# A small Pool memset with its own semaphore ahead of each key/value gather in the edge stage

A Trainium2 kernel in raw Bass, reviewed for correctness before it was run.

## The reference

~~~python
import numpy as np
import jax
import jax.numpy as jnp
def _softmax(x, axis=-1):
    return jax.nn.softmax(x, axis=axis)
def _gelu(x):
    return jax.nn.gelu(x, approximate=True)
def _silu(x):
    return jax.nn.silu(x)
def _sigmoid(x):
    return jax.nn.sigmoid(x)
def _layernorm(x, axis=-1, eps=1e-05):
    m = jnp.mean(x, axis=axis, keepdims=True)
    v = jnp.var(x, axis=axis, keepdims=True)
    return (x - m) / jnp.sqrt(v + eps)
def _scatter_add(tgt, idx, src, axis=0):
    return tgt.at[idx].add(src)
def _segment_sum(src, seg, n):
    return jax.ops.segment_sum(src, seg, n)
kernel_name = 'mk_gnn_preln_d1_gnn_r8_7d2c9c'
def setup_inputs(seed: int=0):
    np.random.seed(seed)
    _w = jnp.asarray
    def _rec_inputs():
        import jax
        import jax.numpy as jnp
        _gk = jax.random.key(seed)
        x = -0.000202 + 1 * jax.random.normal(jax.random.fold_in(_gk, 1), (6250, 128), jnp.float32)
        src = jax.random.randint(jax.random.fold_in(_gk, 2), (100000,), 0, 6250, jnp.int32)
        dst = jnp.minimum((6250 * jax.random.uniform(jax.random.fold_in(_gk, 3), (100000,)) ** 2.0).astype(jnp.int32), 49999)
        _o = jnp.argsort(dst, stable=True)
        src = src[_o]
        dst = dst[_o]
        edge_type_8 = jax.random.randint(jax.random.fold_in(_gk, 12), (100000,), 0, 8, jnp.int32)
        node_type_8 = jax.random.randint(jax.random.fold_in(_gk, 13), (6250,), 0, 8, jnp.int32)
        return (x, src, dst, edge_type_8, node_type_8)
    x, src, dst, edge_type_8, node_type_8 = _rec_inputs()
    def _L0_gnn_setup():
        import jax, jax.numpy as jnp
        import numpy as np
        N = 6250
        E = 50000
        HID = 128
        H = 8
        HS = HID // H
        TN = 8
        R = 8
        L = 2
        OUT = 128
        EPS = 1e-05
        SQRT_D = float(np.sqrt(HS))
        def typed_linear(x, types, W):
            out = jnp.zeros((x.shape[0], W.shape[-1]), x.dtype)
            for t in range(W.shape[0]):
                out = out + jnp.where((types == t)[:, None], x @ W[t], 0.0)
            return out
        def rel_apply(h, etype, W):
            out = jnp.zeros_like(h)
            for r in range(W.shape[1]):
                out = out + jnp.where((etype == r)[:, None, None], jnp.einsum('ehi,hio->eho', h, W[:, r]), 0.0)
            return out
        def gt_layer(x, src, dst, ntype, etype, Wk, Wq, Wv, Wa, pri, Watt, Wmsg, skip, g, b):
            n = x.shape[0]
            k = typed_linear(x, ntype, Wk).reshape(n, H, HS)
            q = typed_linear(x, ntype, Wq).reshape(n, H, HS)
            v = typed_linear(x, ntype, Wv).reshape(n, H, HS)
            k_j, q_i, v_j = (k[src], q[dst], v[src])
            kw = rel_apply(k_j, etype, Watt)
            a = (kw * q_i).sum(-1) * pri[:, etype].T / SQRT_D
            amax = jax.ops.segment_max(a, dst, num_segments=n)
            ex = jnp.exp(a - amax[dst])
            den = jax.ops.segment_sum(ex, dst, num_segments=n)
            alpha = ex / (den[dst] + 1e-16)
            m = rel_apply(v_j, etype, Wmsg)
            agg = jax.ops.segment_sum(alpha[..., None] * m, dst, num_segments=n)
            out = jax.nn.silu(typed_linear(agg.reshape(n, HID), ntype, Wa))
            al = jax.nn.sigmoid(skip[ntype])[:, None]
            out = out * al + x * (1.0 - al)
            mu = out.mean(-1, keepdims=True)
            var = ((out - mu) ** 2).mean(-1, keepdims=True)
            return (out - mu) / jnp.sqrt(var + EPS) * g + b
        key = jax.random.key(seed)
        ks = jax.random.split(key, 12)
        s = 1.0 / np.sqrt(HID)
        sh = 1.0 / np.sqrt(HS)
        return {'x': jax.random.normal(ks[0], (N, HID), jnp.float32), 'edge_index': jax.random.randint(ks[1], (2, E), 0, N, dtype=jnp.int32), 'ntype': jax.random.randint(ks[2], (N,), 0, TN, dtype=jnp.int32), 'etype': jax.random.randint(ks[3], (E,), 0, R, dtype=jnp.int32), 'Wk': jax.random.normal(ks[4], (L, TN, HID, HID), jnp.float32) * s, 'Wq': jax.random.normal(ks[5], (L, TN, HID, HID), jnp.float32) * s, 'Wv': jax.random.normal(ks[6], (L, TN, HID, HID), jnp.float32) * s, 'Wa': jax.random.normal(ks[7], (L, TN, HID, HID), jnp.float32) * s, 'pri': jnp.ones((L, H, R), jnp.float32), 'Watt': jax.random.normal(ks[8], (L, H, R, HS, HS), jnp.float32) * sh, 'Wmsg': jax.random.normal(ks[9], (L, H, R, HS, HS), jnp.float32) * sh, 'skip': jnp.ones((L, TN), jnp.float32), 'ln_g': jnp.ones((L, HID), jnp.float32), 'ln_b': jnp.zeros((L, HID), jnp.float32), 'Wff': jax.random.normal(ks[10], (HID, OUT), jnp.float32) * s, 'bff': jnp.zeros((OUT,), jnp.float32)}
    _L0_gnn_all = _L0_gnn_setup()
    _L0_gnn_in = {k: v for k, v in _L0_gnn_all.items() if k in ('Wk', 'Wq', 'Wv', 'Wa', 'pri', 'Watt', 'Wmsg', 'skip', 'ln_g', 'ln_b', 'Wff', 'bff')}
    del _L0_gnn_all
    return {'x': x, 'src': src, 'dst': dst, 'edge_type_8': edge_type_8, 'node_type_8': node_type_8, 'L0_gnn_Wk': _L0_gnn_in['Wk'], 'L0_gnn_Wq': _L0_gnn_in['Wq'], 'L0_gnn_Wv': _L0_gnn_in['Wv'], 'L0_gnn_Wa': _L0_gnn_in['Wa'], 'L0_gnn_pri': _L0_gnn_in['pri'], 'L0_gnn_Watt': _L0_gnn_in['Watt'], 'L0_gnn_Wmsg': _L0_gnn_in['Wmsg'], 'L0_gnn_skip': _L0_gnn_in['skip'], 'L0_gnn_ln_g': _L0_gnn_in['ln_g'], 'L0_gnn_ln_b': _L0_gnn_in['ln_b'], 'L0_gnn_Wff': _L0_gnn_in['Wff'], 'L0_gnn_bff': _L0_gnn_in['bff']}
def reference(x, src, dst, edge_type_8, node_type_8, L0_gnn_Wk, L0_gnn_Wq, L0_gnn_Wv, L0_gnn_Wa, L0_gnn_pri, L0_gnn_Watt, L0_gnn_Wmsg, L0_gnn_skip, L0_gnn_ln_g, L0_gnn_ln_b, L0_gnn_Wff, L0_gnn_bff):
    import jax
    import jax.numpy as jnp
    def _L0_gnn_ref(x, edge_index, ntype, etype, Wk, Wq, Wv, Wa, pri, Watt, Wmsg, skip, ln_g, ln_b, Wff, bff):
        import jax, jax.numpy as jnp
        import numpy as np
        N = 6250
        E = 50000
        HID = 128
        H = 8
        HS = HID // H
        TN = 8
        R = 8
        L = 2
        OUT = 128
        EPS = 1e-05
        SQRT_D = float(np.sqrt(HS))
        def typed_linear(x, types, W):
            out = jnp.zeros((x.shape[0], W.shape[-1]), x.dtype)
            for t in range(W.shape[0]):
                out = out + jnp.where((types == t)[:, None], x @ W[t], 0.0)
            return out
        def rel_apply(h, etype, W):
            out = jnp.zeros_like(h)
            for r in range(W.shape[1]):
                out = out + jnp.where((etype == r)[:, None, None], jnp.einsum('ehi,hio->eho', h, W[:, r]), 0.0)
            return out
        def gt_layer(x, src, dst, ntype, etype, Wk, Wq, Wv, Wa, pri, Watt, Wmsg, skip, g, b):
            n = x.shape[0]
            k = typed_linear(x, ntype, Wk).reshape(n, H, HS)
            q = typed_linear(x, ntype, Wq).reshape(n, H, HS)
            v = typed_linear(x, ntype, Wv).reshape(n, H, HS)
            k_j, q_i, v_j = (k[src], q[dst], v[src])
            kw = rel_apply(k_j, etype, Watt)
            a = (kw * q_i).sum(-1) * pri[:, etype].T / SQRT_D
            amax = jax.ops.segment_max(a, dst, num_segments=n)
            ex = jnp.exp(a - amax[dst])
            den = jax.ops.segment_sum(ex, dst, num_segments=n)
            alpha = ex / (den[dst] + 1e-16)
            m = rel_apply(v_j, etype, Wmsg)
            agg = jax.ops.segment_sum(alpha[..., None] * m, dst, num_segments=n)
            out = jax.nn.silu(typed_linear(agg.reshape(n, HID), ntype, Wa))
            al = jax.nn.sigmoid(skip[ntype])[:, None]
            out = out * al + x * (1.0 - al)
            mu = out.mean(-1, keepdims=True)
            var = ((out - mu) ** 2).mean(-1, keepdims=True)
            return (out - mu) / jnp.sqrt(var + EPS) * g + b
        src, dst = (edge_index[0], edge_index[1])
        emb = x
        for l in range(L):
            emb = gt_layer(emb, src, dst, ntype, etype, Wk[l], Wq[l], Wv[l], Wa[l], pri[l], Watt[l], Wmsg[l], skip[l], ln_g[l], ln_b[l])
        return emb @ Wff + bff
    edge_index = jnp.stack([src, dst])
    h = jnp.maximum(_layernorm(x, axis=-1), 0.0)
    x = x + _L0_gnn_ref(h, edge_index, node_type_8, edge_type_8, L0_gnn_Wk, L0_gnn_Wq, L0_gnn_Wv, L0_gnn_Wa, L0_gnn_pri, L0_gnn_Watt, L0_gnn_Wmsg, L0_gnn_skip, L0_gnn_ln_g, L0_gnn_ln_b, L0_gnn_Wff, L0_gnn_bff)
    return x
_drawn_inputs = setup_inputs
def setup_inputs(seed=0):
    import zlib
    import numpy as np
    out = dict(_drawn_inputs(seed))
    spreads = {'L0_gnn_pri': (1.0, 0.2),
     'L0_gnn_skip': (1.0, 0.2),
     'L0_gnn_ln_g': (1.0, 0.2),
     'L0_gnn_ln_b': (0.0, 0.1),
     'L0_gnn_bff': (0.0, 0.1)}
    factors = {}
    for name, (base, spread) in spreads.items():
        noise = np.random.default_rng([zlib.crc32(name.encode()), seed]).standard_normal(out[name].shape)
        drawn = base * np.exp(spread * noise) if base else spread * noise
        out[name] = jnp.asarray(drawn.astype(out[name].dtype))
    for name, factor in factors.items():
        out[name] = (out[name] * factor).astype(out[name].dtype)
    return out
~~~

## The kernel before

This version passed the check below.

Parts that the change does not touch are left out, as marked.

~~~python
import concourse.bass as bass
from concourse import mybir
from contextlib import ExitStack
F32 = mybir.dt.float32
BF16 = mybir.dt.bfloat16
I32 = mybir.dt.int32
ALU = mybir.AluOpType
ACT = mybir.ActivationFunctionType
AX = mybir.AxisListType
P = 128
N = 6250
E = 100000
D = 128
H = 8
HS = D // H
TN = 8
R = 8
L = 2
NT = 50
NP = NT * P
TT = N // P + TN
AWAY = 1e6
G = 14
GH = G * H
B = 56
U = 3
T = B * G
EP = T * P
Q = 112
K7 = T // Q
W = K7 * P
NB = 16
BIG = 1e30
EPS = 1e-5
NOWHERE = 200
# ... lines 36 to 44 left out
def constants(nc, sb, sem, weights):
# ... lines 46 to 63 left out
    with nc.sbuf_tensor("iota_i", [P, P], I32) as iota_i, nc.Block() as block:
# ... lines 65 to 101 left out
def edge_lists(nc, c, sem, x, ntype, dst, src, etype, edge_dst, edge_key, unsorted, tab, scratch, weights):
    full = E // W
    rest = E - full * W
    EVEN = 96
    s = Signals(sem, "lists")
    with ExitStack() as st:
        sb = lambda n, sh, d=F32: st.enter_context(nc.sbuf_tensor(n, sh, d))
        pb = lambda n, sh: st.enter_context(nc.psum_tensor(n, sh, F32))
# ... lines 110 to 270 left out
def edge_sort(nc, c, sem, edge_dst, edge_key, unsorted, slots):
    s = Signals(sem, "sort")
    C1, C2 = 10, 6
    with ExitStack() as st:
        sb = lambda n, sh, d=F32: st.enter_context(nc.sbuf_tensor(f"s_{n}", sh, d))
# ... lines 276 to 281 left out
        ps = st.enter_context(nc.psum_tensor("s_ps", [P, P], F32))
        ps1 = st.enter_context(nc.psum_tensor("s_ps1", [P, 1], F32))
# ... lines 284 to 394 left out
def edge_tables(nc, c, sem, x, edge_dst, edge_key, tab, scratch):
    s = Signals(sem, "tables")
    with ExitStack() as st:
        sb = lambda n, sh, d=F32: st.enter_context(nc.sbuf_tensor(n, sh, d))
# ... lines 399 to 416 left out
        ps_t = [st.enter_context(nc.psum_tensor(f"e_ps_t{u}", [P, K7 + 1, P], F32)) for u in range(2)]
        ps_h = st.enter_context(nc.psum_tensor("e_ps_h", [P, NT], F32))
        ps_s = st.enter_context(nc.psum_tensor("e_ps_s", [P, 256], F32))
        ps_slot = st.enter_context(nc.psum_tensor("e_ps_slot", [P, 512], F32))
        LOADS = 2
        TL = TT // LOADS
        x_in = [s[f"x_in{n}"] for n in range(LOADS)]
        HALF = B // 2
# ... lines 425 to 583 left out
FLAG_STEPS = (10, 20, 30, 40)
def node_stage(nc, c, s, own, spent, l, tab, scratch, acc, weights, out):
    first, last = l == 0, l == L
    KV, NQ, AG = 3, 3, 8
    ABOUT = 4
    GROUPS = -(-NT // ABOUT)
    HALF_R = R * 2 * HS
# ... lines 591 to 595 left out
    with ExitStack() as st:
        sb = lambda n, sh, d=F32: st.enter_context(nc.sbuf_tensor(f"n{l}_{n}", sh, d))
        pb = lambda n, sh: st.enter_context(nc.psum_tensor(f"n{l}_{n}", sh, F32))
# ... lines 599 to 814 left out
                def root(k):
                    four = slice(4 * k, 4 * k + 4)
                    act.wait_ge(s["var"], k + 1)
                    a.activation(var[:, four], var[:, four], ACT.Sqrt).then_inc(s["root"], 1)
                def normed(i):
                    act.wait_ge(s["off"], i // 4 + 1)
                    a.activation(h[:, i, :], xr[:, i, 0:D], ACT.Relu, bias=off[:, i:i + 1], scale=rstd[:, i:i + 1]).then_inc(s["norm"], 1)
                def rows_turned(i):
                    act.wait_ge(s["turn"], i + 1)
                    if i >= 2:
                        act.wait_ge(s["y_ps" if last else "qkv"], i - 1)
                    if first:
                        ins = a.activation(ht[i % 2][:, :], ps_turn[:, 0:P], ACT.Copy)
                    else:
                        ins = a.activation(ht[i % 2][:, :], ps_turn[:, 0:P], ACT.Identity, bias=shift[:, 0:1], scale=gain[:, 0:1])
                    ins.then_inc(s["ht"], 1)
                def rows_out(i, q):
                    if q == 0:
                        act.wait_ge(s["rel"], i + 1)
                        if i >= KV:
                            act.wait_ge(kv_put[i % KV], count(kv_put, i, i // KV))
                    a.activation(kv[i % KV][:, :, :, q * 32:(q + 1) * 32].rearrange("p r a f -> p a r f"),
                                 wide[:, q, :].rearrange("p (a r f) -> p a r f", a=2, r=R), ACT.Copy).then_inc(s["kv_a"], 1)
                def projected(i):
                    act.wait_ge(s["qkv"], i + 1)
                    if i >= 2:
                        act.wait_ge(s["rel"], i - 1)
                    a.activation(kv_t[i % 2][:, :, :], pairs(ps_out), ACT.Copy).then_inc(s["kv_t"], 1)
                def queries_out(i):
                    if i >= NQ:
                        act.wait_ge(q_put[i % NQ], count(q_put, i, i // NQ))
                    act.wait_ge(s["qkv"], i + 1)
                    a.activation(q_sb[i % NQ][:, :], ps_out[:, 2 * P:3 * P], ACT.Copy).then_inc(s["q_sb"], 1)
                def step(i):
                    if real(i) and not last:
                        rows_out(i, 0)
                        rows_out(i, 1)
                    if real(i + 1) and not last:
                        projected(i + 1)
                        queries_out(i + 1)
                    if real(i + 2):
                        rows_turned(i + 2)
                    if real(i + 4) and (i + 4) % 4 == 0:
                        root((i + 4) // 4)
                    if real(i + 3) and first:
                        normed(i + 3)
                    if real(i + 9) and not first:
                        silu(i + 9)
                    if real(i + 10) and not first:
                        sums_turned(i + 10)
                over(step)
            @block.tensor
            def _(pe):
                t = nc.tensor
                if not first:
                    for k in range(GROUPS):
                        if k >= 4:
                            pe.wait_ge(s["agg_a" if k % 2 else "agg_v"], k // 2 - 1)
                        for g in range(min(ABOUT, NT - k * ABOUT)):
                            at = (k * ABOUT + g) * P
                            ins = t.transpose(wide[:, k % 4, g * P:(g + 1) * P], acc[:, at:at + P], c["ident"][:, :])
                        ins.then_inc(s["sums_t"], 1)
                def turn_sums(i):
                    pe.wait_ge(ag_in[i % AG], count(ag_in, i, i // AG + 1))
                    if i >= 1:
                        pe.wait_ge(s["ag_t"], i)
                    t.transpose(ps_ag[:, 0:P], ag[i % AG][:, :], c["ident"][:, :]).then_inc(s["ag_ps"], 1)
                def linear(i):
                    pe.wait_ge(s["ag_t"], i + 1)
                    pe.wait_ge(s["wa_of"], i + 1)
                    if i >= 1:
                        pe.wait_ge(s["silu"], i)
                    t.matmul(ps_lin[:, 0:D], ag_t[i % 2][:, :], wa[i % 3][:, :], start=True, stop=True).then_inc(s["lin"], 1)
                def turn_rows(i):
                    pe.wait_ge(s["norm"], i + 1)
                    if i >= 1:
                        pe.wait_ge(s["ht"], i)
                    t.transpose(ps_turn[:, 0:P], h[:, i, :], c["ident"][:, :]).then_inc(s["turn"], 1)
                def project(i):
                    pe.wait_ge(s["ht"], i + 1)
                    pe.wait_ge(s["w_of"], i + 1)
                    if i >= 1:
                        pe.wait_ge(s["kv_t"], i)
                        pe.wait_ge(s["q_sb"], i)
                    w = w_of[i % 3]
                    t.matmul(ps_out[:, 0:P], w[:, 0, :], ht[i % 2][:, :], start=True, stop=True)
                    t.matmul(ps_out[:, P:2 * P], w[:, 1, :], ht[i % 2][:, :], start=True, stop=True)
                    t.matmul(ps_out[:, 2 * P:3 * P], ht[i % 2][:, :], w[:, 2, :], start=True, stop=True).then_inc(s["qkv"], 1)
                def relate(i):
                    pe.wait_ge(s["kv_t"], i + 1)
                    if i == 0:
                        pe.wait_ge(s["built"], 1)
                        if not first:
                            pe.wait_ge(s["agg_v"], -(-GROUPS // 2))
                            pe.wait_ge(s["agg_a"], GROUPS // 2)
                    else:
                        pe.wait_ge(s["kv_a"], 2 * i)
                        pe.wait_ge(s["kv_v"], 2 * i)
                    for k in range(2):
                        for q in range(4):
                            at = slice(q * 32, (q + 1) * 32)
                            ins = t.matmul(wide[:, q, k * HALF_R:(k + 1) * HALF_R], kv_t[i % 2][at, k, :],
                                           bd[k][at, :, :].rearrange("p r f -> p (r f)"), start=True, stop=True)
                    ins.then_inc(s["rel"], 1)
                def finish(i):
                    pe.wait_ge(s["ht"], i + 1)
                    if i >= 1:
                        pe.wait_ge(s["y"], i)
                    t.matmul(ps_out[:, 0:D], ht[i % 2][:, :], wff[:, :], start=True, stop=True).then_inc(s["y_ps"], 1)
                def step(i):
                    if real(i) and not last:
                        relate(i)
                    if real(i + 1) and not last:
                        project(i + 1)
                    if real(i + 9) and not first:
                        linear(i + 9)
                    if real(i + 2):
                        turn_rows(i + 2)
                    if real(i + 10) and not first:
                        turn_sums(i + 10)
                    if real(i + 1) and last:
                        finish(i + 1)
                over(step)
            @block.gpsimd
            def _(pool):
                g = nc.gpsimd
                at = lambda ap, i: bass.IndirectOffsetOnAxis(ap=ap[:, i:i + 1], axis=0)
                def gather(i):
                    if i == 0:
                        pool.wait_ge(s["blank"], AG)
                        pool.wait_ge(s["agg_out"], 16 * GROUPS)
                    if i >= AG:
                        pool.wait_ge(s["ag_ps"], i - AG + 1)
                    g.indirect_dma_start(out=ag[i % AG][:, :], out_offset=None, in_=scratch["agg"][:, :], in_offset=at(tab["sum_row"], i),
                                         bounds_check=NP - 1, oob_is_err=False).then_inc(ag_in[i % AG], 16)
                def put_q(i):
                    pool.wait_ge(s["q_sb"], i + 1)
                    g.indirect_dma_start(out=scratch["q"][:, :], out_offset=at(tab["slot"], i), in_=q_sb[i % NQ][:, :], in_offset=None,
                                         bounds_check=NP - 1, oob_is_err=False).then_inc(q_put[i % NQ], 16)
                def put_kv(i):
                    pool.wait_ge(s["kv_a"], 2 * i + 2)
                    pool.wait_ge(s["kv_v"], 2 * i + 2)
                    g.indirect_dma_start(out=scratch["kv"].rearrange("(n r) d -> n (r d)", r=R), out_offset=at(tab["id"], i),
                                         in_=kv[i % KV][:, :, :, :].rearrange("p r a d -> p (r a d)"), in_offset=None,
                                         bounds_check=N - 1, oob_is_err=False).then_inc(kv_put[i % KV], 16)
                def put_out(i):
                    pool.wait_ge(s["y"], i + 1)
                    g.indirect_dma_start(out=out[:, :], out_offset=at(tab["id"], i), in_=y[i % NQ][:, :], in_offset=None,
                                         bounds_check=N - 1, oob_is_err=False).then_inc(q_put[i % NQ], 16)
                if not first:
                    for i in range(AG - 1):
                        gather(i)
                def step(i):
                    if real(i + 9 + AG) and not first:
                        gather(i + 9 + AG)
                    if real(i):
                        if last:
                            put_out(i)
                        else:
                            put_kv(i)
                    if real(i + 1) and not last:
                        put_q(i + 1)
                over(step)
                for u in range(NQ):
                    pool.wait_ge(q_put[u], count(q_put, u, len(range(u, TT, NQ))))
                if not last:
                    for u in range(KV):
                        pool.wait_ge(kv_put[u], count(kv_put, u, len(range(u, TT, KV))))
FOUR = 4
EDGE_TILES = -(-E // P)
SIZES = (G,) * (B - 1) + (EDGE_TILES - (B - 1) * G,)
BATCHES = len(SIZES)
FIRST = tuple(sum(SIZES[:b]) for b in range(BATCHES + 1))
FOURS = tuple(tuple(range(g, min(g + FOUR, n)) for g in range(0, n, FOUR)) for n in SIZES)
GROUP = tuple(sum(len(fours) for fours in FOURS[:b]) for b in range(BATCHES + 1))
UNTIL = tuple(FIRST[b] + four[-1] + 1 for b in range(BATCHES) for four in FOURS[b])
def edge_stage(nc, c, s, rows_in, spent, l, tab, scratch, acc, weights):
    q_in = [s[f"q_in{u}"] for u in range(2)]
    ranks_in = [s[f"ranks_in{u}"] for u in range(2)]
    EARLY = 8
    with ExitStack() as st:
        sb = lambda n, sh, d=F32: st.enter_context(nc.sbuf_tensor(f"g{l}_{n}", sh, d))
        pb = lambda n, sh: st.enter_context(nc.psum_tensor(f"g{l}_{n}", sh, F32))
        rows = [sb(f"rows{j}", [P, G, 2 * D]) for j in range(U)]
        qw = [sb(f"qw{u}", [P, G, D]) for u in range(2)]
        rank_row = sb("rank_row", [P, G * P], BF16)
        hot_t = [sb(f"hot_t{u}", [P, G, P]) for u in range(2)]
        hot = [sb(f"hot{j}", [P, G, P]) for j in range(U)]
        score = sb("score", [P, G, H])
        top, shifted, exp_t, total, alpha = (sb(n, [GH, P]) for n in ("top", "shifted", "exp_t", "total", "alpha"))
        ends = sb("ends", [GH, 4, G])
        tops, sums_of = sb("tops", [H, T + 1]), sb("sums_of", [H, T + 1])
        before, joint, coeff, add = (sb(n, [H, G]) for n in ("before", "joint", "coeff", "add"))
        below, grown, part, share = (sb(n, [H, 2, G]) for n in ("below", "grown", "part", "share"))
        whole = sb("whole", [H, G])
        seam = sb("seam", [GH, P + 1], BF16)
        same = sb("same", [GH, P + 1], BF16)
        scale = [sb(f"scale{u}", [P, 2, G]) for u in range(2)]
        gained = [sb(f"gained{u}", [P, FOUR]) for u in range(2)]
        ps_q = [pb(f"ps_q{u}", [P, FOUR, D]) for u in range(2)]
        ps_hot = [pb(f"ps_hot{u}", [P, FOUR, P]) for u in range(2)]
        ps_sum = [pb(f"ps_sum{u}", [P, FOUR, P]) for u in range(2)]
        ps_a, ps_b = pb("ps_a", [P, 512]), pb("ps_b", [P, 512])
        score_t, ends_ps = ps_a[0:GH, 0:P], ps_a[0:H, P:P + 4 * G]
        fwd, upto, number_ps = ps_a[0:GH, 2 * P:3 * P], ps_a[0:GH, 3 * P:4 * P], ps_a[:, 2 * P - 1:2 * P]
        inverse = fwd
        alpha_ps, scale_ps = ps_b[:, 0:GH], ps_b[:, P:P + 2 * G]
        first_top, last_top, first_sum, last_sum = (ends_ps[:, n * G:(n + 1) * G] for n in range(4))
        def over(body, more):
            for b in range(BATCHES + more):
                body(b)
        def in_flight(b):
            return tuple(b - n if 0 <= b - n < BATCHES else None for n in range(3))
        def loaded(b, late):
            return 16 * sum(max(n - EARLY, 0) if late else min(n, EARLY) for n in SIZES[b % U:b + 1:U])
        def windows(engine, regs, b, g):
            if g == 0:
                at, n = FIRST[b] // G * NB, SIZES[b]
                engine.reg_load(regs[0:n], tab["w0"][0:1, at:at + n])
            return engine.snap(regs[g], min_val=0, max_val=N)
        with nc.Block(no_gpsimd_drain=True) as block:
            @block.sync
            def _(sp):
                spent.clear(sp)
                regs = [sp.alloc_register(f"sp_window{l}_{k}") for k in range(G)]
                def ranks(b):
                    of = scratch["rank16"][FIRST[b] * P:FIRST[b + 1] * P].rearrange("(o w) -> o w", o=1)
                    sp.dma_start(rank_row[:, 0:SIZES[b] * P], of.to_broadcast([P, SIZES[b] * P])).then_inc(ranks_in[b % 2], 16)
                def batch(b):
                    if b >= 2:
                        sp.wait_ge(s["spread"], GROUP[b - 1])
                    for g in range(SIZES[b]):
                        w = windows(sp, regs, b, g)
                        sp.dma_start(qw[b % 2][:, g, :], scratch["q"][bass.ds(w, P), :]).then_inc(q_in[b % 2], 16)
                    if b + 1 < BATCHES:
                        sp.wait_ge(s["hot_t"], b + 1)
                        ranks(b + 1)
                ranks(0)
                load_linears(sp, c, weights, l + 1)
                over(batch, 0)
                sp.wait_ge(c["w_in"], 16 * (3 + 4 * min(l + 1, L - 1) + (l + 1) // L))
            @block.gpsimd
            def _(pool):
                g_ = nc.gpsimd
                def batch(b):
                    for g in range(SIZES[b]):
                        if g % FOUR == 0 and b >= U:
                            pool.wait_ge(s["sums"], GROUP[b - U] + g // FOUR + 1)
                        at = FIRST[b] + g
                        g_.indirect_dma_start(out=rows[b % U][:, g, :], out_offset=None, in_=scratch["kv"][:, :],
                                              in_offset=bass.IndirectOffsetOnAxis(ap=tab["key"][:, at:at + 1], axis=0)).then_inc(rows_in[2 * (b % U) + (g >= EARLY)], 16)
                over(batch, 0)
            @block.vector
            def _(dve):
                v = nc.vector
                def one_hot(b):
                    n = SIZES[b]
                    dve.wait_ge(ranks_in[b % 2], 16 * (b // 2 + 1))
                    if b >= 2:
                        dve.wait_ge(s["spread"], GROUP[b - 1])
                        dve.wait_ge(s["turned_ps"], GROUP[b - 1])
                    v.tensor_tensor(hot_t[b % 2][:, 0:n, :].rearrange("p g e -> p (g e)"), rank_row[:, 0:n * P], number_ps.to_broadcast([P, n * P]),
                                    ALU.is_equal).then_inc(s["hot_t"], 1)
                def products(b, k):
                    four = FOURS[b][k]
                    if k == 0:
                        dve.wait_ge(rows_in[2 * (b % U)], loaded(b, False))
                    if k * FOUR == EARLY:
                        dve.wait_ge(rows_in[2 * (b % U) + 1], loaded(b, True))
                    half = rows[b % U][:, four[0]:four[-1] + 1, 0:D]
                    dve.wait_ge(s["spread"], GROUP[b] + k + 1)
                    v.tensor_tensor(half, half, ps_q[(GROUP[b] + k) % 2][:, 0:len(four), :], ALU.mult).then_inc(s["prod"], 1)
                def scores(b):
                    n = SIZES[b]
                    dve.wait_ge(s["prod"], GROUP[b + 1])
                    v.reduce_sum(score[:, 0:n, :], rows[b % U][:, 0:n, 0:D].rearrange("p g (h d) -> p g h d", h=H),
                                 axis=AX.X).then_inc(s["score"], 1)
                def of_tiles(a, rows_):
                    return c["tile_mask"][0:rows_, :].rearrange("p (o g) -> p o g", o=1).to_broadcast([rows_, 2, G]), \
                        a[0:rows_, 0:P:P - 1].rearrange("p (a o) -> p a o", o=1).to_broadcast([rows_, 2, G])
                def own_maxima(b):
                    m = SIZES[b] * H
                    dve.wait_ge(s["score_t"], b + 1)
                    dve.wait_ge(s["flags"], 2 * b + 2)
                    v.tensor_tensor_scan(fwd[0:m, :], seam[0:m, 0:P], score_t[0:m, :], -BIG, ALU.add, ALU.max).then_inc(s["chain"], 1)
                    dve.wait_ge(s["chain"], b * CHAIN + 1)
                    v.tensor_tensor_scan(top[0:m, ::-1], seam[0:m, 1:P + 1][:, ::-1], fwd[0:m, ::-1], -BIG, ALU.add, ALU.max).then_inc(s["chain"], 1)
                    dve.wait_ge(s["chain"], b * CHAIN + 2)
                    v.tensor_tensor(shifted[0:m, :], score_t[0:m, :], top[0:m, :], ALU.subtract).then_inc(s["shifted"], 1)
                    mask, two = of_tiles(top, m)
                    v.tensor_tensor(ends[0:m, 0:2, :], mask, two, ALU.mult).then_inc(s["ends"], 1)
                def own_shares(b):
                    m = SIZES[b] * H
                    dve.wait_ge(s["exp_t"], b + 1)
                    v.tensor_tensor_scan(upto[0:m, :], same[0:m, 0:P], exp_t[0:m, :], 0.0, ALU.mult, ALU.add).then_inc(s["chain"], 1)
                    dve.wait_ge(s["chain"], b * CHAIN + 3)
                    v.tensor_tensor_scan(total[0:m, ::-1], seam[0:m, 1:P + 1][:, ::-1], upto[0:m, ::-1], -BIG, ALU.add, ALU.max).then_inc(s["chain"], 1)
                    dve.wait_ge(s["chain"], b * CHAIN + 4)
                    mask, two = of_tiles(total, m)
                    v.tensor_tensor(ends[0:m, 2:4, :], mask, two, ALU.mult).then_inc(s["ends"], 1)
                    v.reciprocal(inverse[0:m, :], total[0:m, :]).then_inc(s["chain"], 1)
                    dve.wait_ge(s["chain"], b * CHAIN + 5)
                    v.tensor_tensor(alpha[0:m, :], exp_t[0:m, :], inverse[0:m, :], ALU.mult).then_inc(s["alpha"], 1)
                def joined_tops(b):
                    at, n = FIRST[b], SIZES[b]
                    dve.wait_ge(s["ends_ps"], b + 1)
                    v.tensor_tensor_scan(tops[:, at + 1:at + 1 + n], tab["pass"][:, at:at + n], last_top[:, 0:n],
                                         tops[:, at:at + 1], ALU.add, ALU.max).then_inc(s["chain"], 1)
                    dve.wait_ge(s["chain"], b * CHAIN + 6)
                    v.tensor_tensor(before[:, 0:n], tops[:, at:at + n], tab["new"][:, at:at + n], ALU.add).then_inc(s["chain"], 1)
                    dve.wait_ge(s["chain"], b * CHAIN + 7)
                    v.tensor_tensor(joint[:, 0:n], before[:, 0:n], first_top[:, 0:n], ALU.max).then_inc(s["chain"], 1)
                    dve.wait_ge(s["chain"], b * CHAIN + 8)
                    v.tensor_tensor(below[:, 1, 0:n], first_top[:, 0:n], joint[:, 0:n], ALU.subtract).then_inc(s["below"], 1)
                    v.tensor_tensor(below[:, 0, 0:n], before[:, 0:n], joint[:, 0:n], ALU.subtract).then_inc(s["below"], 1)
                def joined_sums(b):
                    at, n = FIRST[b], SIZES[b]
                    dve.wait_ge(s["grown"], b + 1)
                    v.scalar_tensor_tensor(out=coeff[:, 0:n], in0=tab["pass"][:, at:at + n], scalar=0.0, in1=grown[:, 0, 0:n], op0=ALU.is_equal, op1=ALU.mult).then_inc(s["chain"], 1)
                    v.scalar_tensor_tensor(out=add[:, 0:n], in0=tab["pass"][:, at:at + n], scalar=0.0, in1=grown[:, 1, 0:n], op0=ALU.is_lt, op1=ALU.max).then_inc(s["chain"], 1)
                    v.tensor_tensor(part[:, 1, 0:n], grown[:, 1, 0:n], first_sum[:, 0:n], ALU.mult).then_inc(s["chain"], 1)
                    dve.wait_ge(s["chain"], b * CHAIN + 10)
                    v.tensor_tensor(add[:, 0:n], add[:, 0:n], last_sum[:, 0:n], ALU.mult).then_inc(s["chain"], 1)
                    dve.wait_ge(s["chain"], b * CHAIN + 12)
                    v.tensor_tensor_scan(sums_of[:, at + 1:at + 1 + n], coeff[:, 0:n], add[:, 0:n], sums_of[:, at:at + 1],
                                         ALU.mult, ALU.add).then_inc(s["chain"], 1)
                    dve.wait_ge(s["chain"], b * CHAIN + 13)
                    v.tensor_tensor(part[:, 0, 0:n], grown[:, 0, 0:n], sums_of[:, at:at + n], ALU.mult).then_inc(s["chain"], 1)
                    dve.wait_ge(s["chain"], b * CHAIN + 14)
                    v.tensor_tensor(whole[:, 0:n], part[:, 0, 0:n], part[:, 1, 0:n], ALU.add).then_inc(s["chain"], 1)
                    dve.wait_ge(s["chain"], b * CHAIN + 15)
                    v.reciprocal(whole[:, 0:n], whole[:, 0:n]).then_inc(s["chain"], 1)
                    dve.wait_ge(s["chain"], b * CHAIN + 16)
                    v.tensor_tensor(share[:, :, 0:n], part[:, :, 0:n], whole[:, 0:n].rearrange("p (o g) -> p o g", o=1).to_broadcast([H, 2, n]),
                                    ALU.mult).then_inc(s["share"], 1)
                def gains(b, k):
                    four, q = FOURS[b][k], GROUP[b] + k
                    dve.wait_ge(s["scale_sb"], b + 1)
                    dve.wait_ge(s["sums"], q + 1)
                    if q >= 2:
                        dve.wait_ge(s["joined"], UNTIL[q - 2])
                    v.tensor_tensor(gained[q % 2][:, 0:len(four)], ps_sum[q % 2][:, 0:len(four), 0], scale[b % 2][:, 1, four[0]:four[-1] + 1],
                                    ALU.mult).then_inc(s["gained"], 1)
                def messages(b):
                    n = SIZES[b]
                    dve.wait_ge(s["alpha_ps"], b + 1)
                    half = rows[b % U][:, 0:n, D:2 * D].rearrange("p g (h d) -> p g h d", h=H)
                    v.tensor_tensor(half, half, alpha_ps[:, 0:n * H].rearrange("p (g h o) -> p g h o", h=H, o=1).to_broadcast([P, n, H, HS]),
                                    ALU.mult).then_inc(s["message"], 1)
                def step(b):
                    new, mid, old = in_flight(b)
                    has = lambda batch, k: batch is not None and k < len(FOURS[batch])
                    if has(new, 0):
                        products(new, 0)
                    if mid is not None:
                        own_maxima(mid)
                    if has(old, 0):
                        gains(old, 0)
                    if has(new, 1):
                        products(new, 1)
                    if b + 1 < BATCHES:
                        one_hot(b + 1)
                    if mid is not None:
                        own_shares(mid)
                    if has(old, 1):
                        gains(old, 1)
                    if mid is not None:
                        joined_tops(mid)
                        messages(mid)
                        joined_sums(mid)
                    if has(new, 2):
                        products(new, 2)
                    if has(new, 3):
                        products(new, 3)
                    if has(old, 2):
                        gains(old, 2)
                    if new is not None:
                        scores(new)
                    if has(old, 3):
                        gains(old, 3)
                v.memset(acc[:, :], 0.0).then_inc(s["zeroed"], 1)
                v.memset(tops[:, 0:1], -BIG).then_inc(s["zeroed"], 1)
                v.memset(sums_of[:, 0:1], 0.0).then_inc(s["zeroed"], 1)
                v.tensor_copy(number_ps, c["number"][:, :]).then_inc(s["zeroed"], 1)
                dve.wait_ge(s["zeroed"], 4)
                one_hot(0)
                over(step, 2)
            @block.scalar
            def _(act):
                a = nc.scalar
                regs = [act.alloc_register(f"act_window{l}_{k}") for k in range(G)]
                def means(b, k):
                    q = GROUP[b] + k
                    for n, g in enumerate(FOURS[b][k]):
                        w, tile = windows(act, regs, b, g), FIRST[b] + g
                        if n == 0:
                            act.wait_ge(s["gained"], q + 1)
                        if tile == 0:
                            act.wait_ge(s["zeroed"], 4)
                        else:
                            act.wait_ge(s["copied"], tile)
                        a.activation(acc[:, bass.ds(w + 1, P - 1)], ps_sum[q % 2][:, n, 1:P], ACT.Copy).then_inc(s["copied"], 1)
                        if tile > 0:
                            act.wait_ge(s["joined"], tile)
                        at = acc[:, bass.ds(w, 1)]
                        a.activation(at, at, ACT.Identity, scale=scale[b % 2][:, 0, g:g + 1], bias=gained[q % 2][:, n:n + 1]).then_inc(s["joined"], 1)
                def turned(b, k):
                    four, q = FOURS[b][k], GROUP[b] + k
                    act.wait_ge(s["turned_ps"], q + 1)
                    a.activation(hot[b % U][:, four[0]:four[-1] + 1, :], ps_hot[q % 2][:, 0:len(four), :], ACT.Copy).then_inc(s["turned"], 1)
                def flags(b):
                    m, first = SIZES[b] * H, FIRST[b] % G * H
                    if b >= 1:
                        act.wait_ge(s["alpha"], b)
                    of_batch = tab["seam"][first:first + m, FIRST[b] // G, :]
                    a.activation(seam[0:m, :], of_batch, ACT.Copy).then_inc(s["flags"], 1)
                    a.activation(same[0:m, :], of_batch, ACT.Relu, bias=c["ones"][first:first + m, 0:1]).then_inc(s["flags"], 1)
                def step(b):
                    new, mid, old = in_flight(b)
                    has = lambda batch, k: batch is not None and k < len(FOURS[batch])
                    if mid is not None:
                        act.wait_ge(s["shifted"], mid + 1)
                        a.activation(exp_t[0:SIZES[mid] * H, :], shifted[0:SIZES[mid] * H, :], ACT.Exp).then_inc(s["exp_t"], 1)
                    if has(old, 0):
                        means(old, 0)
                    if has(new, 0):
                        turned(new, 0)
                    if has(old, 1):
                        means(old, 1)
                    if mid is not None:
                        act.wait_ge(s["below"], 2 * mid + 2)
                        a.activation(grown[:, :, 0:SIZES[mid]], below[:, :, 0:SIZES[mid]], ACT.Exp).then_inc(s["grown"], 1)
                    if has(new, 1):
                        turned(new, 1)
                    if has(old, 2):
                        means(old, 2)
                    if has(new, 2):
                        turned(new, 2)
                    if mid is not None:
                        act.wait_ge(s["scale_ps"], mid + 1)
                        a.activation(scale[mid % 2][:, :, 0:SIZES[mid]], scale_ps[:, 0:2 * SIZES[mid]].rearrange("p (a g) -> p a g", a=2), ACT.Copy).then_inc(s["scale_sb"], 1)
                    if has(old, 3):
                        means(old, 3)
                    if has(new, 3):
                        turned(new, 3)
# ... lines 1260 to 1332 left out
CHAIN = 16
def gnn(nc: bass.Bass, x, src, dst, edge_type_8, node_type_8, Wk, Wq, Wv, Wa, pri, Watt, Wmsg, skip, ln_g, ln_b,
# ... lines 1335 to 1337 left out
    dram = lambda n, sh, d=F32: nc.dram_tensor(n, sh, d, kind="Internal").ap()
# ... lines 1339 to 1342 left out
    with ExitStack() as st:
        sb = lambda n, s, d=F32: st.enter_context(nc.sbuf_tensor(n, s, d))
        sem = lambda n: st.enter_context(nc.semaphore(n))
# ... lines 1346 to 1354 left out
        tab["x"] = early.enter_context(nc.sbuf_tensor("node_x", [P, TT, D], F32))
        tab["ranks"] = early.enter_context(nc.sbuf_tensor("tile_ranks", [GH, B, P], BF16))
        places = ExitStack()
        tab["row_b"] = places.enter_context(nc.sbuf_tensor("row_b", [P, P], BF16))
        tab["at_place"] = places.enter_context(nc.sbuf_tensor("at_place", [P, NT, P], BF16))
        tab["in_tile"] = places.enter_context(nc.sbuf_tensor("in_tile", [P, NT, TT], BF16))
# ... lines 1361 to 1375 left out
_INS = ["x", "src", "dst", "edge_type_8", "node_type_8"] + ["L0_gnn_" + n for n in (
    "Wk", "Wq", "Wv", "Wa", "pri", "Watt", "Wmsg", "skip", "ln_g", "ln_b", "Wff", "bff")]
def kernel(**inputs):
# ... lines 1379 to 1383 left out
    for name in _INS:
        a = _np.ascontiguousarray(inputs[name])
        arrays[f"in_{name}"] = a
        args.append(nc.dram_tensor(f"in_{name}", a.shape, mybir.dt.from_np(a.dtype), kind="ExternalInput").ap())
    out = nc.dram_tensor("out_nodes", (N, D), F32, kind="ExternalOutput").ap()
# ... lines 1389 to 1392 left out
~~~

## The change

The edge stage gathers key and value rows with one indirect DMA per 128-edge tile, all issued from the Pool queue. This version adds a short Pool memset of a 32-column scratch tile, `idle`, before each gather, so that a fixed amount of Pool work separates one gather from the next. A new semaphore counts the memsets, and each memset waits for the one before it so that writes to the shared tile stay ordered. The results of the layer are meant to stay as they were.

~~~diff
--- before.py
+++ after.py
@@ -1006,8 +1006,9 @@
         tops, sums_of = sb("tops", [H, T + 1]), sb("sums_of", [H, T + 1])
         before, joint, coeff, add = (sb(n, [H, G]) for n in ("before", "joint", "coeff", "add"))
         below, grown, part, share = (sb(n, [H, 2, G]) for n in ("below", "grown", "part", "share"))
         whole = sb("whole", [H, G])
+        idle = sb("idle", [P, 32])
         seam = sb("seam", [GH, P + 1], BF16)
         same = sb("same", [GH, P + 1], BF16)
         scale = [sb(f"scale{u}", [P, 2, G]) for u in range(2)]
         gained = [sb(f"gained{u}", [P, FOUR]) for u in range(2)]
@@ -1060,8 +1061,11 @@
                     for g in range(SIZES[b]):
                         if g % FOUR == 0 and b >= U:
                             pool.wait_ge(s["sums"], GROUP[b - U] + g // FOUR + 1)
                         at = FIRST[b] + g
+                        if at > 0:
+                            pool.wait_ge(s["idle"], at)
+                        g_.memset(idle[:, :], 0.0).then_inc(s["idle"], 1)
                         g_.indirect_dma_start(out=rows[b % U][:, g, :], out_offset=None, in_=scratch["kv"][:, :],
                                               in_offset=bass.IndirectOffsetOnAxis(ap=tab["key"][:, at:at + 1], axis=0)).then_inc(rows_in[2 * (b % U) + (g >= EARLY)], 16)
                 over(batch, 0)
             @block.vector
~~~

## The check

The check is the build for the chip, then a run in the instruction-level simulator with its race detector on. The run must end, and the outputs must be finite and agree with the reference within bounds. The ways it can end:

A. it passes
B. a data race: two accesses to the same memory (SBUF, PSUM or DRAM) that nothing orders, a PSUM bank conflict among them
C. a semaphore race: a wait that different increments can meet, or an increment or clear that is not ordered with a wait and can change what the wait sees
D. deadlock or hang: instructions wait on each other for ever, whether the build finds the cycle, the simulator stops, or the run times out
E. NaN or inf turns up in an output or on the way
F. wrong values: finite, but they differ from the reference by more than the check allows
G. a read of memory that was never written or still holds another tile's data, or an access out of bounds
H. the build refuses the kernel: no space, an operand or instruction that the hardware rules do not allow, or a check of the builder such as low-precision accumulation
I. the chip stops the program with an error

## The review, before the run

The change touches three things: the buffer `idle`, the semaphore `s["idle"]`, and the pace of the Pool stream.

**Writes to `idle`.** Only Pool writes it and nothing reads it, so no unwritten byte can reach an output. Consecutive memsets overwrite the same bytes. `pool.wait_ge(s["idle"], at)` orders each after the previous one, including across batches.

**Counts.** `EDGE_TILES` is 782, `SIZES` is 55 batches of 14 plus one of 12, and `at = FIRST[b] + g` runs 0 to 781 without a gap. Before memset `at` exactly `at` increments have been issued, and the wait asks for `at`. Tile 0 is guarded by `if at > 0`. Only one engine increments the semaphore, so no other increment can meet a wait. The top value is 782, the same as for `s["joined"]` and `s["copied"]`.

**Start value in the second layer.** The wait needs a count that starts at zero. `s["joined"]`, `s["copied"]` and `s["chain"]` already need that in each layer. The shown part of the scheme is `spent.clear(sp)` at the head of the next stage. `Signals` itself is not shown, but names such as `s[f"x_in{n}"]` suggest that an entry is made on first use, so `idle` should be cleared with the rest.

**Deadlock.** The added wait depends only on an earlier Pool memset, which depends on no other engine. The old wait on `s["sums"]` still precedes it with the same number. Gathers of batch b still wait for the sums of batch b-3. No cycle is added.

**Gather buffers.** `rows[b % U]`, `rows_in` and `loaded(b, late)` are unchanged. Each DMA still adds 16 to the same semaphore, so DVE's waits keep their meaning. The gather does not touch `idle`.

**Space and rules.** `idle` takes 128 bytes per partition. The edge stage's own tensors come to about 107 KB per partition (`rows` 43,008, `hot` 21,504, `qw` and `hot_t` 14,336 each). The accumulator and tables lie beside them, within about 208 KB usable according to the Trainium skill (SBUF page). A Pool memset of fp32 SBUF is an ordinary instruction and involves no PSUM. One more semaphore is needed out of the 256 on the core, of which some are reserved. The total is not visible, so a small risk remains there.

**Numerics and port contention.** No operand of the calculation changes. Sharing the SBUF port pair with DVE can cost time but not values.

**Least trusted place: the end of the block.** The memset for tile 781 raises `s["idle"]` to 782, and no line waits for 782. The block is `nc.Block(no_gpsimd_drain=True)`. Before the change Pool issued only gathers here, and DVE waits for all of them through `rows_in`. Now one Pool compute instruction finishes without a waiter.

After the block, the next stage's SP clears the semaphore, and the next stage's tensors can reuse the bytes of `idle`. If the flag removes Pool's only completion fence, the clear is unordered with the last increment, a semaphore race. The reused bytes would also be a data race. The gather issued after that memset is no fence by itself. The Trainium skill (PSUM page) says that sequencer instructions wait only for dispatch of earlier work, so a bare barrier on Pool would not help either.

If the closing barrier still drains each engine's compute, and the flag omits only a separate wait for Pool's DMA work, the last memset is covered. The explicit `q_put` and `kv_put` waits at the end of the node stage fit that reading, since they wait for DMAs only. In the edge stage, ACT's last `s["joined"]` increments also have no waiter, so block exit must order compute completion for at least that engine. No shown line settles it for Pool. The covered reading is somewhat likelier, and a closing `pool.wait_ge(s["idle"], EDGE_TILES)` would remove the doubt.

Chances: A 0.62, B 0.11, C 0.17, D 0.02, E 0.01, F 0.01, G 0.01, H 0.04, I 0.01.

Forecast: A

## The result

The version failed with a semaphore race.

~~~text
SemaphoreRace: SP (I-36369) clears semaphore 183:edges_idle from 782 to 0 but is not ordered after these increments of it, which may then land after it:
  Pool (I-14661) (incremented it to 782)
~~~

## The repair

A later version passed the same check. Against the failing version:

~~~diff
--- before.py
+++ after.py
@@ -1062,18 +1062,19 @@
                         if g % FOUR == 0 and b >= U:
                             pool.wait_ge(s["sums"], GROUP[b - U] + g // FOUR + 1)
                         at = FIRST[b] + g
                         if at > 0:
                             pool.wait_ge(s["idle"], at)
                         g_.memset(idle[:, :], 0.0).then_inc(s["idle"], 1)
                         g_.indirect_dma_start(out=rows[b % U][:, g, :], out_offset=None, in_=scratch["kv"][:, :],
                                               in_offset=bass.IndirectOffsetOnAxis(ap=tab["key"][:, at:at + 1], axis=0)).then_inc(rows_in[2 * (b % U) + (g >= EARLY)], 16)
                 over(batch, 0)
+                pool.wait_ge(s["idle"], EDGE_TILES)
             @block.vector
             def _(dve):
                 v = nc.vector
                 def one_hot(b):
                     n = SIZES[b]
                     dve.wait_ge(ranks_in[b % 2], 16 * (b // 2 + 1))
                     if b >= 2:
                         dve.wait_ge(s["spread"], GROUP[b - 1])
                         dve.wait_ge(s["turned_ps"], GROUP[b - 1])
~~~

## Why

The fault is an increment that nothing waits for before the semaphore is cleared. The line `g_.memset(idle[:, :], 0.0).then_inc(s["idle"], 1)` raises `edges_idle` once per tile. `EDGE_TILES` is the ceiling of 100000 / 128, which is 782, so `at` runs from 0 to 781 and the last memset raises the count to 782.

The only wait in the failing version is `pool.wait_ge(s["idle"], at)`, and it stands before the memset of the same tile. Its largest value is 781, so it covers increments 1 to 781. Increment 782 has no waiter on any engine. That is why the message lists one increment, "(incremented it to 782)", and not 782 of them.

Three things in the code might seem to order the last memset before the clear.

- The gather for tile 781 is issued by Pool after that memset, and DVE waits for it through `rows_in`. No wait on `s["idle"]` stands between the memset and the gather. The Trainium skill (GPSIMD page) says that completion holds back whatever waits on the instruction's semaphore, and does not hold back the next Pool instruction. The arrival of the gather therefore proves nothing about the memset.
- The end of the block does not help, because it is opened with `nc.Block(no_gpsimd_drain=True)`. The message and the repair together show that leaving this block orders what Pool's stream has already waited for. It does not order Pool compute still in flight.
- The clear belongs to SP. In the lines shown, the edge stage's SP stream opens with `spent.clear(sp)`, which by its name clears the semaphores of an earlier stage. By the message, SP sets 782 back to 0 with no path from the completion of the last memset to that clear.

If the increment landed after the clear, the semaphore would start its next use at 1 instead of 0.

The repair adds one line after the loop: `pool.wait_ge(s["idle"], EDGE_TILES)`. Pool's stream now cannot leave the block until increment 782 has landed, and the block's exit orders that wait before SP's clear. The wait can always be met, since exactly 782 increments are issued before it and it depends only on Pool's own memset.

This is a cure and not a silencing. The missing order is supplied, for the semaphore and also for the last write to `idle`, whose bytes may be allotted to other tensors once the stage is over. The other lines in the repair's hunk are context and unchanged. The memset, the `if at > 0` wait and the gather were correct as they stood. The version before the change also passed; in the lines shown, its Pool stream in this block held only waits and gathers.

The evidence does not settle which layer's edge stage the message refers to, nor which later stage holds the reported clear. It does not show whether a data race on the bytes of `idle` would have been reported next. Whether removing `no_gpsimd_drain=True` would also cure the fault is not run.

## On a chip

Probably little harm: an increment that lands after the clear would leave the count one too high, which, in the lines shown, loosens only the order among zero writes to a tile nobody reads, and a memset late enough to zero bytes reused by a later stage is unlikely because the rest of the edge work lies between. The report stands all the same, since no wait or drain that covers the last memset keeps the increment before the clear. This rests on the code; no run on a chip is shown.

## The review in hindsight

The review found the exact place: "no line waits for 782", the flag `no_gpsimd_drain=True`, SP's later clear, and the closing wait that became the repair. It then chose A, with 0.17 on the right letter.

The step that went wrong is "The covered reading is somewhat likelier". It assumed that the flag leaves out only a wait for Pool's DMA work. The flag's own words say that Pool is not drained, and the page the review cites there states that a drain waits for the engine to go fully idle. Taken at its word, the flag removes the fence for Pool compute.

Two supports were weak. The closing `q_put` and `kv_put` waits fit either reading, because the DMAs would need them whether the flag drops only a DMA wait or the whole Pool drain, and the line that opens the node stage's block is left out. The argument from ACT's last `s["joined"]` increments does not carry over to Pool, as the review allowed with "at least that engine", because the flag exempts Pool by name. It also asserted that no waiter exists, although part of the ACT stream and the code after it is left out.

The code before the change held the sign: in the lines shown, Pool issued only gathers in this block and each was waited for through `rows_in`. The change added the first Pool compute instruction visible there, and that is where the exemption matters.

## What to carry to other kernels

When a change adds an increment to a semaphore that is cleared later, compare the last value reached with the largest value any wait asks for; a wait placed before each step, for the steps already issued, does not itself cover the final increment. A later DMA issued by the same engine is no proof that an earlier compute instruction has completed when no wait or drain that covers that instruction stands between the two. In a block that skips an engine's drain, check that every completion still outstanding at the end of that engine's stream is waited for before its semaphore is cleared or its memory is reused.
